# Causal attention score products, both passes: the 384-column matmuls issued in two column stretches

A Trainium2 kernel in raw Bass, reviewed for correctness before it was run.

## The reference

~~~python
import numpy as np
import jax
import jax.numpy as jnp
def _softmax(x, axis=-1):
    return jax.nn.softmax(x, axis=axis)
def _gelu(x):
    return jax.nn.gelu(x, approximate=True)
def _silu(x):
    return jax.nn.silu(x)
def _sigmoid(x):
    return jax.nn.sigmoid(x)
def _layernorm(x, axis=-1, eps=1e-05):
    m = jnp.mean(x, axis=axis, keepdims=True)
    v = jnp.var(x, axis=axis, keepdims=True)
    return (x - m) / jnp.sqrt(v + eps)
def _scatter_add(tgt, idx, src, axis=0):
    return tgt.at[idx].add(src)
def _segment_sum(src, seg, n):
    return jax.ops.segment_sum(src, seg, n)
kernel_name = 'mk_hybrid_d1_jaxref_r4_68a8c7'
def setup_inputs(seed: int=0):
    np.random.seed(seed)
    _w = jnp.asarray
    def _L0_attn_a_setup():
        import jax, jax.numpy as jnp
        import numpy as np
        THETA = 10000.0
        NUM_HEADS = 16
        def _rope_tables(seq_len, d_k, dtype):
            exponent = jnp.arange(d_k // 2, dtype=jnp.float32) * (2.0 / d_k)
            inv_freq = THETA ** (-exponent)
            pos = jnp.arange(seq_len, dtype=jnp.float32)
            angles = pos[:, None] * inv_freq[None, :]
            return (jnp.cos(angles).astype(dtype), jnp.sin(angles).astype(dtype))
        def _apply_rope(x, cos, sin):
            x1 = x[..., 0::2]
            x2 = x[..., 1::2]
            r1 = x1 * cos - x2 * sin
            r2 = x1 * sin + x2 * cos
            return jnp.stack([r1, r2], axis=-1).reshape(x.shape)
        key = jax.random.key(seed)
        ks = jax.random.split(key, 5)
        B, N, D = (2, 1024, 256)
        std = (2.0 / (D + D)) ** 0.5
        return {'x': jax.random.normal(ks[0], (B, N, D), dtype=jnp.float32), 'Wq': jax.random.normal(ks[1], (D, D), dtype=jnp.float32) * std, 'Wk': jax.random.normal(ks[2], (D, D), dtype=jnp.float32) * std, 'Wv': jax.random.normal(ks[3], (D, D), dtype=jnp.float32) * std, 'Wo': jax.random.normal(ks[4], (D, D), dtype=jnp.float32) * std}
    _L0_attn_a_in = _L0_attn_a_setup()
    def _L0_attn_b_setup():
        import jax, jax.numpy as jnp
        import numpy as np
        HEADS = 16
        DIM_HEAD = 64
        key = jax.random.key(seed)
        k1, k2, k3, k4 = jax.random.split(key, 4)
        B, T, D = (4, 256, 256)
        x = jax.random.normal(k1, (B, T, D), dtype=jnp.float32)
        w_qkv = jax.random.normal(k2, (3 * HEADS * DIM_HEAD, D), dtype=jnp.float32) * (1.0 / np.sqrt(D))
        w_out = jax.random.normal(k3, (D, HEADS * DIM_HEAD), dtype=jnp.float32) * (1.0 / np.sqrt(HEADS * DIM_HEAD))
        rel_bias = jax.random.normal(k4, (2 * 256 - 1, HEADS), dtype=jnp.float32) * 0.02
        return {'x': x, 'w_qkv': w_qkv, 'w_out': w_out, 'rel_bias': rel_bias}
    _L0_attn_b_in = _L0_attn_b_setup()
    def _L0_ffn_setup():
        import jax, jax.numpy as jnp
        import numpy as np
        CAPACITY_FACTOR = 0.5
        NUM_HEADS = 16
        key = jax.random.key(seed)
        ks = jax.random.split(key, 6)
        B, N, D = (4, 1024, 256)
        s = 1.0 / np.sqrt(D)
        return {'token_inputs': jax.random.normal(ks[0], (B, N, D), jnp.float32), 'Wg': jax.random.normal(ks[1], (D, 1), jnp.float32) * s, 'Wq': jax.random.normal(ks[2], (D, D), jnp.float32) * s, 'Wk': jax.random.normal(ks[3], (D, D), jnp.float32) * s, 'Wv': jax.random.normal(ks[4], (D, D), jnp.float32) * s, 'Wo': jax.random.normal(ks[5], (D, D), jnp.float32) * s}
    _L0_ffn_in = _L0_ffn_setup()
    _d = {'L0_attn_a_x': _L0_attn_a_in['x'], 'L0_attn_a_Wq': _L0_attn_a_in['Wq'], 'L0_attn_a_Wk': _L0_attn_a_in['Wk'], 'L0_attn_a_Wv': _L0_attn_a_in['Wv'], 'L0_attn_a_Wo': _L0_attn_a_in['Wo'], 'L0_attn_b_w_qkv': _L0_attn_b_in['w_qkv'], 'L0_attn_b_w_out': _L0_attn_b_in['w_out'], 'L0_attn_b_rel_bias': _L0_attn_b_in['rel_bias'], 'L0_ffn_Wg': _L0_ffn_in['Wg'], 'L0_ffn_Wq': _L0_ffn_in['Wq'], 'L0_ffn_Wk': _L0_ffn_in['Wk'], 'L0_ffn_Wv': _L0_ffn_in['Wv'], 'L0_ffn_Wo': _L0_ffn_in['Wo']}
    _x0 = _d['L0_attn_a_x']
    _d['L0_attn_a_x'] = jax.random.normal(jax.random.fold_in(jax.random.key(seed), 1), (8, 512, 256), dtype=_x0.dtype)
    del _x0
    return _d
def reference(L0_attn_a_x, L0_attn_a_Wq, L0_attn_a_Wk, L0_attn_a_Wv, L0_attn_a_Wo, L0_attn_b_w_qkv, L0_attn_b_w_out, L0_attn_b_rel_bias, L0_ffn_Wg, L0_ffn_Wq, L0_ffn_Wk, L0_ffn_Wv, L0_ffn_Wo):
    def _L0_attn_a_ref(x, Wq, Wk, Wv, Wo):
        import jax, jax.numpy as jnp
        import numpy as np
        THETA = 10000.0
        NUM_HEADS = 16
        def _rope_tables(seq_len, d_k, dtype):
            exponent = jnp.arange(d_k // 2, dtype=jnp.float32) * (2.0 / d_k)
            inv_freq = THETA ** (-exponent)
            pos = jnp.arange(seq_len, dtype=jnp.float32)
            angles = pos[:, None] * inv_freq[None, :]
            return (jnp.cos(angles).astype(dtype), jnp.sin(angles).astype(dtype))
        def _apply_rope(x, cos, sin):
            x1 = x[..., 0::2]
            x2 = x[..., 1::2]
            r1 = x1 * cos - x2 * sin
            r2 = x1 * sin + x2 * cos
            return jnp.stack([r1, r2], axis=-1).reshape(x.shape)
        B, N, D = x.shape
        H = NUM_HEADS
        d_k = D // H
        def proj(W):
            y = jnp.einsum('oi,bni->bno', W, x)
            return y.reshape(B, N, H, d_k).transpose(0, 2, 1, 3)
        Q, K, V = (proj(Wq), proj(Wk), proj(Wv))
        cos, sin = _rope_tables(N, d_k, x.dtype)
        Q = _apply_rope(Q, cos, sin)
        K = _apply_rope(K, cos, sin)
        scores = jnp.einsum('bhnd,bhmd->bhnm', Q, K) / jnp.sqrt(jnp.asarray(d_k, x.dtype))
        causal = jnp.tril(jnp.ones((N, N), dtype=bool))
        scores = jnp.where(causal, scores, -jnp.inf)
        attn = jax.nn.softmax(scores, axis=-1)
        out = jnp.einsum('bhnm,bhmd->bhnd', attn, V)
        out = out.transpose(0, 2, 1, 3).reshape(B, N, D)
        return jnp.einsum('oi,bni->bno', Wo, out)
    def _L0_attn_b_ref(x, w_qkv, w_out, rel_bias):
        import jax, jax.numpy as jnp
        import numpy as np
        HEADS = 16
        DIM_HEAD = 64
        b, t, _ = x.shape
        h, dh = (HEADS, DIM_HEAD)
        scale = dh ** (-0.5)
        qkv = x @ w_qkv.T
        qkv = qkv.reshape(b, t, dh, 3, h).transpose(3, 0, 4, 1, 2)
        q, k, v = (qkv[0], qkv[1], qkv[2])
        scores = jnp.einsum('bhid,bhjd->bhij', q, k) * scale
        rel = jnp.arange(t)[None, :] - jnp.arange(t)[:, None] + (t - 1)
        bias = rel_bias[rel]
        scores = scores + bias.transpose(2, 0, 1)[None]
        attn = jax.nn.softmax(scores, axis=-1)
        out = jnp.einsum('bhij,bhjd->bhid', attn, v)
        out = out.transpose(0, 2, 1, 3).reshape(b, t, h * dh)
        return out @ w_out.T
    def _L0_ffn_ref(token_inputs, Wg, Wq, Wk, Wv, Wo):
        import jax, jax.numpy as jnp
        import numpy as np
        CAPACITY_FACTOR = 0.5
        NUM_HEADS = 16
        B, N, D = token_inputs.shape
        C = int(N * CAPACITY_FACTOR)
        H = NUM_HEADS
        dh = D // H
        gate = jax.nn.sigmoid((token_inputs @ Wg)[..., 0])
        _, idx = jax.lax.top_k(gate, C)
        attn_in = jnp.take_along_axis(token_inputs, idx[..., None], axis=1)
        q = (attn_in @ Wq).reshape(B, C, H, dh)
        k = (attn_in @ Wk).reshape(B, C, H, dh)
        v = (attn_in @ Wv).reshape(B, C, H, dh)
        scores = jnp.einsum('bqhd,bkhd->bhqk', q, k) / jnp.sqrt(jnp.float32(dh))
        attn = jax.nn.softmax(scores, axis=-1)
        o = jnp.einsum('bhqk,bkhd->bqhd', attn, v).reshape(B, C, D) @ Wo
        gate_sel = jnp.take_along_axis(gate, idx, axis=1)
        out = jnp.zeros_like(token_inputs)
        out = out.at[jnp.arange(B)[:, None], idx].set(o * gate_sel[..., None])
        return out
    x = L0_attn_a_x
    x = x + _L0_attn_a_ref(_layernorm(x, axis=-1), L0_attn_a_Wq, L0_attn_a_Wk, L0_attn_a_Wv, L0_attn_a_Wo)
    x = x + _L0_ffn_ref(_layernorm(x, axis=-1), L0_ffn_Wg, L0_ffn_Wq, L0_ffn_Wk, L0_ffn_Wv, L0_ffn_Wo)
    x = x + _L0_attn_b_ref(_layernorm(x, axis=-1), L0_attn_b_w_qkv, L0_attn_b_w_out, L0_attn_b_rel_bias)
    x = x + _L0_ffn_ref(_layernorm(x, axis=-1), L0_ffn_Wg, L0_ffn_Wq, L0_ffn_Wk, L0_ffn_Wv, L0_ffn_Wo)
    return x
_drawn_inputs = setup_inputs
def setup_inputs(seed=0):
    import zlib
    import numpy as np
    out = dict(_drawn_inputs(seed))
    spreads = {}
    factors = {'L0_attn_b_rel_bias': 35.359}
    for name, (base, spread) in spreads.items():
        noise = np.random.default_rng([zlib.crc32(name.encode()), seed]).standard_normal(out[name].shape)
        drawn = base * np.exp(spread * noise) if base else spread * noise
        out[name] = jnp.asarray(drawn.astype(out[name].dtype))
    for name, factor in factors.items():
        out[name] = (out[name] * factor).astype(out[name].dtype)
    return out
~~~

## The kernel before

This version passed the check below.

Parts that the change does not touch are left out, as marked.

~~~python
from collections import namedtuple
from contextlib import ExitStack
import concourse.bass as bass
from concourse import mybir
F32 = mybir.dt.float32
BF16 = mybir.dt.bfloat16
ALU = mybir.AluOpType
ACT = mybir.ActivationFunctionType
AXIS = mybir.AxisListType
P = 128
B, T, D = 8, 512, 256
NT, NC = T // P, D // P
H = 16
DH = D // H
DB = 64
CAP = T // 2
NS = CAP // P
PAIRS = H // 2
REL = 2 * 256 - 1
BAND = T + (NT - 1) * P
EPS = 1e-5
FAR = 1e30
BANKS = 8
ROWS_HELD = 6
CONSTS = 8
SBUF_FROM, SBUF_TO = 16512, 229376
Step = namedtuple("Step", "kind s l n q", defaults=(0, 0))
Unit = namedtuple("Unit", "banks reader no freed")
Causal = namedtuple("Causal", "Qz K1 PTc xnTc mcol Vx rsums")
Gated = namedtuple("Gated", "Qzf K1f PTf pick logit_junk gate_row above tie turnedf scaledf OTf spread_t xgT of mcolf Vxf rsums z "
                   "gate rank")
UNITS = {
# ... lines 33 to 43 left out
PARTS = {"c_va": 3, "c_vb": 3, "b_val": 4, "b_y": 2}
RAISES = {
# ... lines 46 to 76 left out
WORK = {
# ... lines 78 to 129 left out
TILES = {"c_p1": 1, "c_p2": 1, "f_p1": 1, "f_p2": 1, "b_row": 2, "b_val": 4, "c_va": 3, "c_vb": 3, "f_va": 3, "f_vb": 3}
ENTRY = {"c_xt": 0.056, "b_tr": 0.056, "c_m": 0.056, "f_row": 0.056, "f_m": 0.056, "b_xt": 0.056, "f_spread": 0.0,
# ... lines 132 to 134 left out
LEAVE = {"b_row": 0.097, "b_val": 0.1, "f_p1": 0.115, "f_p2": 0.0, "f_va": 0.1, "f_vb": 0.1, "c_va": 0.1,
         "c_vb": 0.1, ("c_p1", 0): 0.02, ("c_p1", 1): 0.0, ("c_p1", 2): 0.108, ("c_p2", 0): 0.108, ("c_p2", 1): 0.0,
         ("c_p2", 2): 0.0, "rest": 0.094}
TAIL = {"pe": 0.0, "act": 0.11, "dve": 0.083, "pool": 0.03}
PE_OUT, SIGNAL, HAND_OVER = 0.22, 0.06, 0.055
STORE_LOAD, FETCH, COLUMNS = 6.5, 5.0, 4.0
SEVERAL = {"c_p1": 3, "c_p2": 3, "c_va": 3, "c_vb": 3, "b_row": 4, "b_nrm": 4, "b_tr": 4, "b_val": 4, "b_y": 2}
# ... lines 142 to 147 left out
CYCLE = 2805
PLACE = {
# ... lines 150 to 431 left out
def in_order(steps):
# ... lines 433 to 447 left out
    while ready:
# ... lines 449 to 488 left out
        if x.kind in ("c_ln", "f_ln", "b_ln"):
            xn_held = True
        if x.kind in ("c_xt", "b_xt", "f_gather"):
            xn_held = False
# ... lines 493 to 541 left out
def hybrid_kernel(nc, x_in, wqk_a, wv_a, wo_a, w_b, wo_b, band_in, wg_f, wq_f, wk_f, wv_f, wo_f,
                  cos_in, sin_in, sides_in, out):
    with ExitStack() as ctx:
# ... lines 545 to 554 left out
        def sem(name):
            return ctx.enter_context(nc.semaphore(name))
# ... lines 557 to 596 left out
        PT = sb("PT", [P, 2, 2, NT, T])
        OTb = sb("OTb", [P, PAIRS, T])
        assert at[0] - side[1] >= 4 * (10240 + 1024 + 2048)
        band = sb("band", [P, 2, 2, BAND])
        peak = sb("peak", [P, 8, 2])
        total = sb("total", [P, 8, 2])
        rtotal = sb("rtotal", [P, 8, 2])
        assert at[0] <= SBUF_TO, at[0]
        def causal_memory(i):
            def part(name, columns, shape):
                return over(side[i], columns, f"{name}{i}", shape)
            return Causal(part("Qz", 0, [P, 2, 2, T]), part("K1", 2048, [P, 2, 2, T]), part("PTc", 4096, [P, 10 * T]),
                          part("xnTc", 9216, [P, NC, T]), part("mcol", 10240, [P, 2, NT, P]) if i else mcol,
                          part("Vx", 11264, [P, NT, H, 2 * DH]) if i else Vx, rsums[i])
        def gated_memory(i):
            def part(name, columns, shape):
                return over(side[i], columns, f"{name}{i}", shape)
            two = slice(NS * i, NS * i + NS)
            return Gated(part("Qzf", 0, [P, 2, 2, CAP]), part("K1f", 1024, [P, 2, 2, CAP]),
                         part("PTf", 2048, [P, 2, 4, NS, CAP]), part("pick", 2048, [P, NT, CAP]),
                         part("logit_junk", 3072, [P, NT, D]), part("gate_row", 4096, [P, T]),
                         nc.alloc_sbuf_tensor_at(f"above{i}", [P, NT, T], BF16, offset=side[i] + 4 * 4608),
                         nc.alloc_sbuf_tensor_at(f"tie{i}", [P, NT, P], BF16, offset=side[i] + 4 * 5632),
                         part("turnedf", 6144, [P, 4, CAP]), part("scaledf", 7168, [P, NC, CAP]), part("OTf", 7680, [P, NC, CAP]),
                         part("spread_t", 8192, [P, NS, T]), part("xgT", 9216, [P, NC, CAP]), part("of", 9216, [P, NS, D]),
                         mcol[:, :, two, :], Vx[:, two], rsums[i], z[i], gate[i], rank[i])
        causal = [causal_memory(i) for i in range(2)]
        gated = [gated_memory(i) for i in range(2)]
        def memory(step):
            return {"c": causal, "f": gated}[step.kind[0]][place_of(step.s, step.l)] if step.kind[0] != "b" else None
        ps = ctx.enter_context(nc.psum_tensor("ps", [P, BANKS, T], F32))
        w_qk = sem("w_qk")
        w_rope = sem("w_rope")
        w_va = sem("w_va")
        w_sides = sem("w_sides")
        w_oa = sem("w_oa")
        w_rest = sem("w_rest")
        consts = sem("consts")
        const_step = sem("const_step")
        act_full = sem("act_full")
        act_read = sem("act_read")
        dve_full = sem("dve_full")
        dve_read = sem("dve_read")
        full_of = {"act": act_full, "dve": dve_full}
        read_by = {"act": act_read, "dve": dve_read}
        stats_done = sem("stats_done")
        mv_done = sem("mv_done")
        veps_done = sem("veps_done")
        rstd_done = sem("rstd_done")
        xn_done = sem("xn_done")
        logit_done = sem("logit_done")
        sig_exp_done = sem("sig_exp_done")
        sig_sum_done = sem("sig_sum_done")
        gate_done = sem("gate_done")
        above_done = sem("above_done")
        pick_done = sem("pick_done")
        swirl_done = sem("swirl_done")
        rope_done = sem("rope_done")
        halves_q_done = sem("halves_q_done")
        halves_k_done = sem("halves_k_done")
        chosen_done = sem("chosen_done")
        sums_done = sem("sums_done")
        scaled_done = sem("scaled_done")
        heads_done = sem("heads_done")
        top_done = sem("top_done")
        peak_done = sem("peak_done")
        exp_done = sem("exp_done")
        rtotal_done = sem("rtotal_done")
        norm_done = sem("norm_done")
        blank = [sem(f"blank{i}") for i in range(2)]
        x_loaded = [[sem(f"x_loaded{s}{i}") for i in range(2)] for s in range(2)]
        x_stored = [sem(f"x_stored{s}") for s in range(2)]
        band_loaded = [sem(f"band_loaded{i}") for i in range(2)]
        wb_loaded = [sem(f"wb_loaded{i}") for i in range(2)]
        xv = x_in.rearrange("b (t p) d -> b p t d", p=P)
        ov = out.rearrange("b (t p) d -> b p t d", p=P)
        C_P1 = {0: (0, 1), 1: (2,), 2: (3,)}
        C_P2 = {0: (0,), 1: (1,), 2: (2, 3)}
        C_PT_AT = {0: 0, 1: 4 * T, 2: 7 * T}
        def c_p1_parts(u):
            o, parts = 0, []
            for t in C_P1[u]:
                w = (t + 1) * P
                parts.append((t, o, w))
                o += w
            return parts
        def c_p2_parts(u):
            o, parts = 0, []
            for t in C_P2[u]:
                w = T - t * P
                parts.append((t, o, w))
                o += w
            return parts, o
        def pt_c(m, u):
            _, w = c_p2_parts(u)
            o = C_PT_AT[u]
            return m.PTc[:, o:o + 4 * w].rearrange("p (h n) -> p h n", h=4)
        def group(g):
            return slice(32 * g, 32 * g + 32)
        def half(e):
            return slice(DB * e, DB * e + DB)
        def tile_of(t):
            return slice(t * P, (t + 1) * P)
        def max_places(dst, e):
            return dst.rearrange("p (h r) -> p h r", r=32)[:, :, DH * (1 - e)]
        def product(o, pairs):
            for i, (w, r) in enumerate(pairs):
                last = nc.tensor.matmul(o, w, r, start=(i == 0), stop=(i == len(pairs) - 1))
            return last
        def load_x(sp, s):
            for i in range(2):
                two = slice(2 * i, 2 * i + 2)
                sp.dma_start(x[:, s % 2, two], xv[s][:, two]).then_inc(x_loaded[s % 2][i], 16)
        def layers():
            plan = Plan(whole())
            pairs = PAIRS * B
            reached = {}
            def at_least(engine, s, value):
                if value > reached.get((id(engine), s.num), 0):
                    reached[id(engine), s.num] = value
                    engine.wait_ge(s, value)
            def pair_step(kind, k, q=0):
                return Step(kind, k // PAIRS, 2, k % PAIRS, q)
            def y_step(s, l, i):
                return Step({0: "c_y", 2: "b_y"}.get(l, "f_y"), s, l, i, int(l == 2))
            def bank(step, name="o"):
                u = plan.units[step, name]
                first, last = u.banks[0], u.banks[-1]
                return ps[:, first, :] if first == last else ps[:, first:last + 1, :]
            def names(step):
                return [u[0] for u in UNITS[step.kind]]
            def last_unit(step, now):
                return plan.unit(step, now, names(step)[-1])
            def halves(m, step):
                both = (m.Qz if step.kind in ("c_q", "c_hq") else m.K1)[:, step.n]
                return both[:, 0], both[:, 1]
            def moments_of(step, i):
                if step.kind == "c_ln":
                    return plan.after("moments", step, step) - 1 + i
                return plan.after("moments", y_step(step.s, step.l - 1, i), step)
            with nc.Block(no_gpsimd_drain=True) as block:
                @block.sync
                def _(sp):
                    load_x(sp, 0)
                    sp.dma_start(wqk[:], wqk_a).then_inc(w_qk, 16)
                    for dst, src in ((cos_t, cos_in), (sin_t, sin_in)):
                        sp.dma_start(dst[:], src).then_inc(w_rope, 16)
                    sp.dma_start(wva[:], wv_a).then_inc(w_va, 16)
                    sp.dma_start(sides[:], sides_in).then_inc(w_sides, 16)
                    load_x(sp, 1)
                    sp.dma_start(woa[:], wo_a).then_inc(w_oa, 16)
                    for dst, src in ((wg, wg_f), (wqf, wq_f), (wkf, wk_f), (wvf, wv_f), (wof, wo_f), (wob, wo_b)):
                        sp.dma_start(dst[:], src).then_inc(w_rest, 16)
                    for i in range(2):
                        sp.dma_start(wb[:, i], w_b[i]).then_inc(wb_loaded[i], 16)
                        sp.dma_start(band[:, i], band_in[i]).then_inc(band_loaded[i], 16)
                    for now in plan.order:
                        kind, s, l, n, q = now
                        m = memory(now)
                        k = PAIRS * s + n
                        if kind == "b_row" and q == NT - 1 and k + 2 < pairs:
                            sp.wait_ge(dve_read, plan.unit(now, now, "o2"))
                            sp.dma_start(band[:, k % 2], band_in[(k + 2) % PAIRS]).then_inc(band_loaded[k % 2], 16)
                        if kind == "b_v" and k + 2 < pairs:
                            sp.wait_ge(act_full, plan.unit(now, now))
                            sp.dma_start(wb[:, k % 2], w_b[(k + 2) % PAIRS]).then_inc(wb_loaded[k % 2], 16)
                        if kind == "f_y" and l == 3:
                            sp.wait_ge(dve_read, plan.unit(now, now))
                            two = slice(2 * n, 2 * n + 2)
                            sp.dma_start(ov[s][:, two], x[:, s % 2, two]).then_inc(x_stored[s % 2], 16)
                            if n == 1:
                                sp.wait_ge(x_stored[s % 2], 32 * (s // 2 + 1))
# ... lines 769 to 771 left out
                def _(pool):
# ... lines 773 to 790 left out
                    g.iota(slot_row[:], pattern=[[1, CAP]], base=0, channel_multiplier=0,
                           allow_small_or_imprecise_dtypes=True).then_inc(consts, 1)
                    for i in range(NS):
                        g.iota(slot_col[:, i:i + 1], pattern=[[1, 1]], base=P * i, channel_multiplier=1,
                               allow_small_or_imprecise_dtypes=True).then_inc(consts, 1)
                    pool.wait_ge(consts, CONSTS)
                    pool.wait_ge(w_rope, 2 * 16)
# ... lines 798 to 831 left out
                def _(act):
                    a = nc.scalar
                    for now in plan.order:
# ... lines 835 to 895 left out
                        if kind == "b_tr":
                            if k >= 2:
                                at_least(act, dve_full, plan.unit(pair_step("b_val", k - 2, 3), now))
                            for e, name in enumerate(names(now)):
                                act.wait_ge(act_full, plan.unit(now, now, name))
                                a.activation(PT[:, k % 2, e, :, tile_of(q)],
                                             bank(now, name).rearrange("p (k n) -> p k n", k=NT),
                                             ACT.Copy).then_inc(act_read, 1)
                @block.vector
                def _(dve):
# ... lines 906 to 928 left out
                    for now in plan.order:
# ... lines 930 to 977 left out
                        if kind in ("c_m", "f_m"):
                            rows = [m.Qz[:, n, e, :] if kind == "c_m" else m.Qzf[:, e, n, :] for e in range(2)]
                            peaks = bank(now) if kind == "c_m" else bank(now)[:, 0:CAP]
                            for e in range(2):
# ... lines 982 to 984 left out
                        if kind in ("c_va", "c_vb") and q == 2 or kind in ("f_va", "f_vb"):
                            e = int(kind[3] == "b")
                            if kind[0] == "c":
                                w, turned, scaled, heads = T, m.K1[:, n, e], m.Qz[:, n, 0], m.Qz[:, n, 1]
                            else:
                                w, turned, scaled, heads = CAP, m.turnedf[:, 2 * n + e], m.scaledf[:, n], m.OTf[:, n]
# ... lines 991 to 1007 left out
                        if kind == "f_row":
# ... lines 1009 to 1011 left out
                            for t in range(NT):
                                v.scalar_tensor_tensor(out=m.tie[:, t, :], in0=m.gate_row[:, tile_of(t)],
                                                       scalar=m.gate[:, t:t + 1], in1=before[:], op0=ALU.is_equal,
                                                       op1=ALU.mult)
# ... lines 1016 to 1055 left out
                        if kind == "b_row":
                            if q == 0:
                                at_least(dve, band_loaded[k % 2], 16 * (k // 2 + 1))
                            if r >= ROWS_HELD:
                                old = r - ROWS_HELD
                                at_least(dve, act_full, last_unit(pair_step("b_tr", old // NT, old % NT), now))
                            lo = (NT - 1 - q) * P
                            for e, name in enumerate(("o", "o2")):
                                dve.wait_ge(dve_full, plan.unit(now, now, name))
                                v.tensor_tensor_reduce(out=probs[:, r % ROWS_HELD, e, :], in0=bank(now, name),
                                                       in1=band[:, k % 2, e, lo:lo + T], scale=1.0, scalar=-3e38,
                                                       op0=ALU.add, op1=ALU.max,
                                                       accum_out=peak[:, r % 8, e:e + 1]).then_inc(dve_read, 1)
                            dve.wait_ge(dve_read, plan.unit(now, now, "o2"))
                            v.tensor_scalar(peak[:, r % 8, :], peak[:, r % 8, :], -1.0, None,
                                            ALU.mult).then_inc(peak_done, 1)
                        if kind == "b_nrm":
                            dve.wait_ge(exp_done, plan.after("exp", Step("b_row", s, l, n, q), now))
                            v.reciprocal(rtotal[:, r % 8, :], total[:, r % 8, :]).then_inc(rtotal_done, 1)
                        if kind == "b_val" and q == 3:
                            v.tensor_copy(OTb[:, n, :], bank(now)).then_inc(dve_read, 1)
                        if kind in ("c_y", "f_y") or kind == "b_y" and q == 1:
                            two = x[:, s % 2, 2 * n:2 * n + 2, :]
                            v.tensor_tensor(two, two, bank(now).rearrange("p (t d) -> p t d", t=2),
                                            ALU.add).then_inc(dve_read, 1)
                            if kind != "f_y" or l < 3:
                                dve.wait_ge(dve_read, plan.unit(now, now))
                                moments(s, n, plan.after("moments", now, now))
                @block.tensor
                def _(pe):
                    te = nc.tensor
                    def room(now, name="o"):
                        for reader, no in sorted(plan.units[now, name].freed.items()):
                            at_least(pe, read_by[reader], no)
                    def full(last, now, name="o"):
                        last.then_inc(full_of[plan.units[now, name].reader], 1)
                    def read(now, step):
                        assert plan.ahead(step, now)
                        reader, no = plan.emptied(step)
                        at_least(pe, read_by[reader], no)
                    def sums(o, parts, count, some=None):
                        for k in some or range(count):
                            for j in range(2):
                                w, r = parts(j, k)
                                last = te.matmul(o[:, j * D:(j + 1) * D], w, r, start=(k == 0 and j == 0),
                                                 stop=(k == count - 1 and j == 1))
                        return last
                    for now in plan.order:
                        kind, s, l, n, q = now
                        m = memory(now)
                        if kind not in UNITS:
                            continue
                        if len(UNITS[kind]) == 1:
                            o = bank(now)
                        if kind in ("c_xt", "b_xt"):
                            ln = Step(kind[0] + "_ln", s, l)
                            at_least(pe, consts, CONSTS)
                            for i in range(2):
                                pe.wait_ge(xn_done, plan.after("xn", ln, now) - 1 + i)
                                for c, name in enumerate(names(now)):
                                    room(now, name)
                                    for t in range(2 * i, 2 * i + 2):
                                        last = te.transpose(bank(now, name)[:, tile_of(t)], xn[:, t, tile_of(c)], ident[:])
                                    if i == 1:
                                        full(last, now, name)
                            continue
                        if kind in ("c_q", "c_k"):
                            read(now, Step("c_xt", s, l))
                            at_least(pe, w_qk, 16)
                            room(now)
                            col = n * P + (D if kind == "c_k" else 0)
                            last = product(o, [(wqk[:, c, col:col + P], m.xnTc[:, c, :]) for c in range(NC)])
                        if kind == "c_v":
                            read(now, Step("c_xt", s, l))
                            at_least(pe, w_va, 16)
                            room(now)
                            for j in range(2):
                                last = product(o[:, j * D:(j + 1) * D], [(m.xnTc[:, c, tile_of(2 * n + j)], wva[:, c, :])
                                                                         for c in range(NC)])
                        if kind == "c_p1":
                            c, e = n // 2, n % 2
                            at_least(pe, halves_q_done, plan.after("halves_q", Step("c_hq", s, l, c), now))
                            at_least(pe, halves_k_done, plan.after("halves_k", Step("c_hk", s, l, c), now))
                            parts = c_p1_parts(q)
                            for name in names(now):
                                room(now, name)
                            o = [bank(now, name) for name in names(now)]
                            for t, at_, w in parts:
                                for h in range(4):
                                    last = te.matmul(o[h][:, at_:at_ + w], m.Qz[group(h), c, e, tile_of(t)],
                                                     m.K1[group(h), c, e, 0:w], start=True, stop=True)
                                    if t == parts[-1][0]:
                                        full(last, now, names(now)[h])
                            continue
                        if kind == "c_m":
                            for e in range(2):
                                read(now, Step("c_p1", s, l, 2 * n + e, 2))
                            room(now)
                            for t in range(NT):
                                last = te.transpose(o[:, tile_of(t)], m.mcol[:, n, t, :], ident[:])
                        if kind == "c_p2":
                            c, e = n // 2, n % 2
                            read(now, Step("c_m", s, l, c))
                            parts = c_p2_parts(q)[0]
                            for name in names(now):
                                room(now, name)
                            o = [bank(now, name) for name in names(now)]
                            for t, at_, w in parts:
                                for h in range(4):
                                    last = te.matmul(o[h][:, at_:at_ + w], m.K1[group(h), c, e, tile_of(t)],
                                                     m.Qz[group(h), c, e, t * P:T], start=True, stop=True)
                                    if t == parts[-1][0]:
                                        full(last, now, names(now)[h])
                            continue
                        if kind in ("c_va", "c_vb"):
                            e = int(kind == "c_vb")
                            for i in range(2):
                                read(now, Step("c_v", s, l, i))
                            pe.wait_ge(chosen_done, plan.after("chosen", Step("c_p2", s, l, 2 * n + e, q), now))
                            if q == 0:
                                room(now)
                            for t, at_, w in c_p2_parts(q)[0]:
                                for h in range(4):
                                    last = te.matmul(o[group(h), t * P:T], m.Vx[:, t, 8 * n + 2 * h + e, :],
                                                     pt_c(m, q)[:, h, at_:at_ + w], start=(t == 0), stop=(t == NT - 1))
                            if q < 2:
                                continue
                        if kind == "c_y":
                            pe.wait_ge(heads_done, max(plan.after("heads", Step("c_vb", s, l, i, 2), now) for i in range(2)))
                            at_least(pe, w_oa, 16)
                            room(now)
                            last = sums(o, lambda j, g: (m.Qz[:, g, 1, tile_of(2 * n + j)], woa[:, g, :]), NC)
                        if kind == "f_row":
                            pe.wait_ge(gate_done, plan.after("gate", Step("f_gate", s, l), now))
                            room(now)
                            for t in range(NT):
                                last = te.transpose(o[:, tile_of(t)], m.gate[:, t:t + 1].to_broadcast([P, P]), ident[:])
                        if kind == "f_rank":
                            pe.wait_ge(above_done, plan.after("above", Step("f_row", s, l), now))
                            room(now)
                            for i in range(NT):
                                last = product(o[:, i:i + 1], [(m.tie[:, i, :], ones[:, 0:1])] +
                                               [(m.above[:, t, tile_of(i)], ones[:, 0:1]) for t in range(NT)])
                        if kind == "f_spread":
                            pe.wait_ge(above_done, plan.after("above", Step("f_row", s, l), now))
                            room(now)
                            for t in range(NT):
                                last = te.matmul(o, ones[:], m.above[:, t, :], start=(t == 0), stop=(t == NT - 1))
                                if t == 0:
                                    for i in range(NT):
                                        te.matmul(o[:, tile_of(i)], ones[:], m.tie[:, i, :], start=False, stop=False)
                        if kind == "f_gather":
                            pe.wait_ge(pick_done, plan.after("pick", Step("f_rank", s, l), now))
                            room(now)
                            for c in range(NC):
                                last = product(o[:, c * CAP:(c + 1) * CAP], [(xn[:, t, tile_of(c)], m.pick[:, t, :])
                                                                             for t in range(NT)])
                        if kind in ("f_q", "f_k"):
                            read(now, Step("f_gather", s, l))
                            room(now)
                            w = wqf if kind == "f_q" else wkf
                            at_least(pe, w_rest, 6 * 16)
                            for h in range(2):
                                last = product(o[:, h * CAP:(h + 1) * CAP], [(w[:, c, tile_of(h)], m.xgT[:, c, :])
                                                                             for c in range(NC)])
                        if kind == "f_v":
                            read(now, Step("f_gather", s, l))
                            at_least(pe, w_rest, 6 * 16)
                            room(now)
                            for j in range(NS):
                                last = product(o[:, j * D:(j + 1) * D], [(m.xgT[:, c, tile_of(j)], wvf[:, c, :])
                                                                         for c in range(NC)])
                        if kind == "f_p1":
                            c, e = n // 2, n % 2
                            read(now, Step("f_q", s, l))
                            read(now, Step("f_k", s, l))
                            for name in names(now):
                                room(now, name)
                            o = [bank(now, name) for name in names(now)]
                            for t in range(NS):
                                for h in range(4):
                                    last = te.matmul(o[h][:, t * CAP:(t + 1) * CAP], m.Qzf[group(h), e, c, tile_of(t)],
                                                     m.K1f[group(h), e, c, :], start=True, stop=True)
                                    if t == NS - 1:
                                        full(last, now, names(now)[h])
                            continue
                        if kind == "f_m":
                            for e in range(2):
                                read(now, Step("f_p1", s, l, 2 * n + e))
                            room(now)
                            for t in range(NS):
                                last = te.transpose(o[:, tile_of(t)], m.mcolf[:, n, t, :], ident[:])
                        if kind == "f_p2":
                            c, e = n // 2, n % 2
                            read(now, Step("f_m", s, l, c))
                            for name in names(now):
                                room(now, name)
                            o = [bank(now, name) for name in names(now)]
                            for t in range(NS):
                                for h in range(4):
                                    last = te.matmul(o[h][:, t * CAP:(t + 1) * CAP], m.K1f[group(h), e, c, tile_of(t)],
                                                     m.Qzf[group(h), e, c, :], start=True, stop=True)
                                    if t == NS - 1:
                                        full(last, now, names(now)[h])
                            continue
                        if kind in ("f_va", "f_vb"):
# ... lines 1262 to 1265 left out
                            for t in range(NS):
                                for h in range(4):
                                    last = te.matmul(o[group(h), 0:CAP], m.Vxf[:, t, 8 * n + 2 * h + e, :],
                                                     m.PTf[:, e, h, t, :], start=(t == 0), stop=(t == NS - 1))
                        if kind == "f_o":
                            pe.wait_ge(heads_done, max(plan.after("heads", Step("f_vb", s, l, i), now) for i in range(2)))
                            room(now)
                            last = sums(o, lambda j, g: (m.OTf[:, g, tile_of(j)], wof[:, g, :]), NC)
                        if kind == "f_y":
                            read(now, Step("f_o", s, l))
                            at_least(pe, dve_read, plan.unit(Step("f_spread", s, l), now))
                            room(now)
                            last = sums(o, lambda j, g: (m.spread_t[:, g, tile_of(2 * n + j)], m.of[:, g, :]), NS)
                        k = PAIRS * s + n
                        r = k * NT + q
# ... lines 1281 to 1286 left out
                        if kind == "b_v":
                            read(now, Step("b_xt", s, l))
                            room(now)
                            for t in range(NT):
                                last = product(o[:, tile_of(t)], [(xnT[:, c, tile_of(t)], wb[:, k % 2, c, 2, :])
                                                                  for c in range(NC)])
                        if kind == "b_row":
                            read(now, Step("b_q", s, l, n))
                            read(now, Step("b_k", s, l, n))
                            for e, name in enumerate(("o", "o2")):
                                room(now, name)
                                full(te.matmul(bank(now, name), QT2[half(e), k % 2, tile_of(q)], KT2[half(e), k % 2, :],
                                               start=True, stop=True), now, name)
                            continue
                        if kind == "b_tr":
                            pe.wait_ge(norm_done, plan.after("norm", Step("b_nrm", s, l, n, q), now))
                            for e, name in enumerate(names(now)):
                                room(now, name)
                                for t in range(NT):
                                    last = te.transpose(bank(now, name)[:, tile_of(t)],
                                                        probs[:, r % ROWS_HELD, e, tile_of(t)], ident[:])
                                full(last, now, name)
                            continue
                        if kind == "b_val":
# ... lines 1311 to 1314 left out
                            for e in range(2):
                                last = te.matmul(o[half(e), :], Vb[:, k % 3, q, half(e)], PT[:, k % 2, e, q, :],
                                                 start=(q == 0), stop=(q == NT - 1))
                            if q < NT - 1:
                                continue
                        if kind == "b_y":
                            if q == 0:
                                read(now, Step("b_val", s, l, PAIRS - 1, 3))
                                room(now)
                            last = sums(o, lambda j, g: (OTb[:, g, tile_of(2 * n + j)], wob[:, g, :]), PAIRS,
                                        range(PAIRS // 2 * q, PAIRS // 2 * (q + 1)))
                            if q == 0:
# ... lines 1327 to 1329 left out
def kernel(L0_attn_a_x, L0_attn_a_Wq, L0_attn_a_Wk, L0_attn_a_Wv, L0_attn_a_Wo, L0_attn_b_w_qkv, L0_attn_b_w_out,
# ... lines 1331 to 1341 left out
    cos2 = np.ascontiguousarray(np.tile(cos.T, (P // DH, 1)))
    sin2 = np.ascontiguousarray(np.tile(sin.T, (P // DH, 1)))
# ... lines 1344 to 1372 left out
    aps = [nc.dram_tensor(k, a.shape, mybir.dt.from_np(a.dtype), kind="ExternalInput").ap() for k, a in ins.items()]
    out = nc.dram_tensor("out", (B, T, D), F32, kind="ExternalOutput").ap()
# ... lines 1375 to 1378 left out
~~~

## The change

The causal layer computes its scores twice: once in `c_p1` for the row peaks and once, transposed, in `c_p2` for the exponentials. Where one product is 384 columns wide, the new helper `stretches` cuts it into two matmuls of 192 columns with the same stationary operand and adjacent output columns. Products of 128, 256 and 512 columns remain one instruction. Each bank still raises its full semaphore once, on the last matmul that writes it.

~~~diff
--- before.py
+++ after.py
@@ -679,8 +679,10 @@
                 w = (t + 1) * P
                 parts.append((t, o, w))
                 o += w
             return parts
+        def stretches(w):
+            return [(0, w // 2), (w // 2, w)] if w == 3 * P else [(0, w)]
         def c_p2_parts(u):
             o, parts = 0, []
             for t in C_P2[u]:
                 w = T - t * P
@@ -1141,10 +1143,11 @@
                                 room(now, name)
                             o = [bank(now, name) for name in names(now)]
                             for t, at_, w in parts:
                                 for h in range(4):
-                                    last = te.matmul(o[h][:, at_:at_ + w], m.Qz[group(h), c, e, tile_of(t)],
-                                                     m.K1[group(h), c, e, 0:w], start=True, stop=True)
+                                    for lo, hi in stretches(w):
+                                        last = te.matmul(o[h][:, at_ + lo:at_ + hi], m.Qz[group(h), c, e, tile_of(t)],
+                                                         m.K1[group(h), c, e, lo:hi], start=True, stop=True)
                                     if t == parts[-1][0]:
                                         full(last, now, names(now)[h])
                             continue
                         if kind == "c_m":
@@ -1161,10 +1164,11 @@
                                 room(now, name)
                             o = [bank(now, name) for name in names(now)]
                             for t, at_, w in parts:
                                 for h in range(4):
-                                    last = te.matmul(o[h][:, at_:at_ + w], m.K1[group(h), c, e, tile_of(t)],
-                                                     m.Qz[group(h), c, e, t * P:T], start=True, stop=True)
+                                    for lo, hi in stretches(w):
+                                        last = te.matmul(o[h][:, at_ + lo:at_ + hi], m.K1[group(h), c, e, tile_of(t)],
+                                                         m.Qz[group(h), c, e, t * P + lo:t * P + hi], start=True, stop=True)
                                     if t == parts[-1][0]:
                                         full(last, now, names(now)[h])
                             continue
                         if kind in ("c_va", "c_vb"):
~~~

## The check

The check is the build for the chip, then a run in the instruction-level simulator with its race detector on. The run must end, and the outputs must be finite and agree with the reference within bounds. The ways it can end:

A. it passes
B. a data race: two accesses to the same memory (SBUF, PSUM or DRAM) that nothing orders, a PSUM bank conflict among them
C. a semaphore race: a wait that different increments can meet, or an increment or clear that is not ordered with a wait and can change what the wait sees
D. deadlock or hang: instructions wait on each other for ever, whether the build finds the cycle, the simulator stops, or the run times out
E. NaN or inf turns up in an output or on the way
F. wrong values: finite, but they differ from the reference by more than the check allows
G. a read of memory that was never written or still holds another tile's data, or an access out of bounds
H. the build refuses the kernel: no space, an operand or instruction that the hardware rules do not allow, or a check of the builder such as low-precision accumulation
I. the chip stops the program with an error

## The review, before the run

**Which products are cut.** `stretches(w)` returns two ranges only for `w == 3 * P`, that is 384. In `c_p1_parts`, u=0 gives widths 128 and 256, u=1 gives 384 (t=2) and u=2 gives 512. In `c_p2_parts`, u=0 gives 512, u=1 gives 384 (t=1) and u=2 gives 256 and 128. So only q=1 of each kind changes, and `at_` is 0 in both cases.

**Indices, `c_p1`, t=2.** The outputs are columns 0:192 and 192:384, and the moving operand is `K1[group(h), c, e, 0:192]` then `192:384`. Together they cover the old `0:w`, with no overlap or gap.

**Indices, `c_p2`, t=1.** The moving slices are `t * P + lo:t * P + hi`, which are 128:320 and 320:512, the old `t * P:T`. For uncut widths `hi` is w = T - t*P, so the slice still ends at T. The stationary operand stays [32, 128], and each output is [128, 192] inside one 512-column bank. In fp32 the second output starts at byte 768, which is aligned.

**PSUM written-bits.** This place deserves the least trust. The second stretch has `start=True` in the bank that the first has just written. By the Trainium skill's PSUM page, such a matmul clears the bits over the bank and the quadrants written, but not the data. That would harm only a group still accumulating there. Each stretch is complete with `start=True, stop=True`, and nothing later adds onto its columns. The version that passed already does this: `c_p1` q=0 writes 0:128 and then 128:384 of each `o[h]`, `c_p2` q=2 writes 256 and then 128 columns, and `f_p1` writes two tiles per bank.

**Semaphore counts.** `if t == parts[-1][0]: full(last, now, names(now)[h])` stands outside the `lo, hi` loop. There is one increment per head and bank, as before, so the values of `act_full` and `dve_full` from `plan.unit` still match. `last` is the second stretch, and matmuls complete in program order, so the increment covers both halves. An increment before the second half would have been a race, but the indentation rules it out.

**Banks reused.** `room(now, name)` for all four names still runs before the first matmul of the unit. Both stretches follow that wait, so neither can overwrite a bank that its reader has not emptied.

**Row tiles.** Head h reads `group(h)`, partitions 32h to 32h+31, and writes its own `o[h]`. Two successive stretches use the same row tile and bank. Different row tiles still write the separate outputs they wrote before, so no new bank conflict between row tiles appears.

**Operands overwritten later.** `K1` and `Qz` become scratch at `c_va`/`c_vb` q=2 (`turned`, `scaled`, `heads`), and `c_m` names `Qz` rows as well. The tensor work whose completion DVE waits for stands after these products in the tensor queue. The added instructions sit at the same points in that queue, so the same later completions cover them. The waits before the reads (`halves_q_done`, `halves_k_done`, `read(now, Step("c_m", s, l, c))`) are unchanged.

**Deadlock.** `plan.order` and every wait target are unchanged. The added matmuls wait for nothing of their own and raise nothing unless they are last. The planner does not take the instruction count from these loops, so its asserts see the same values.

**Names.** `stretches` is defined in `hybrid_kernel` beside `c_p1_parts` and is visible inside `pe`. The `lo` of `b_row` belongs to the vector function. Both changed branches end in `continue`, so `lo`, `hi` and `last` do not leak into later work.

**Numerics.** Each output element is the same 32-term contraction of the same operands. Splitting the free dimension does not change the sum, and the second pass sees the same peaks.

**Cost.** There are 4 extra matmuls per changed unit, each repeating a stationary load. This affects time only.

Chances: A 0.95, B 0.01, C 0.005, D 0.005, E 0.005, F 0.01, G 0.005, H 0.01, I 0.0.

Forecast: A

## The result

The version passed the check. It also gave the right result on a Trainium2 chip.

## Which parts matter

Each of these was run through the same check:

- the change without its part at lines 1145 to 1146 (from `last = te.matmul(o[h][:, at_:at_ + w], m.Qz[group(h), c, e, tile_of(t)`) of the kernel before: passed the check
- the change without its part at lines 1165 to 1166 (from `last = te.matmul(o[h][:, at_:at_ + w], m.K1[group(h), c, e, tile_of(t)`) of the kernel before: passed the check

## Why

The change holds because it divides only the free dimension of two products. Every wait and every increment stays where it was.

**Coverage of the columns.** `stretches(w)` cuts only at `w == 3 * P`, giving (0, 192) and (192, 384). That width occurs once in each pass: t=2 in `c_p1` and t=1 in `c_p2`, both at q=1 with `at_` 0.
- In `c_p1` the moving operand becomes `m.K1[group(h), c, e, lo:hi]`, which covers the old `0:w`.
- In `c_p2` it becomes `t * P + lo:t * P + hi`, that is 128:320 and 320:512, which covers the old `t * P:T`.
- Outputs land at `at_ + lo:at_ + hi`, so the 384 columns are each written once.

Two slips would have broken this; neither was run. Leaving `t * P` out of the `c_p2` operand would have paired keys of tile 1 with queries 0 to 383, which gives wrong values. Starting both outputs at `at_`, as in `at_:at_ + hi - lo`, would have written the second stretch over the first and left columns 192 to 383 with old or unwritten data.

**Two starts in one bank.** The second stretch carries `start=True` in the bank the first has just filled. By the Trainium skill's page "PSUM — Partial Sum Buffer", such a matmul clears written-bits over the bank and the quadrants written, and leaves the data. A cleared bit does harm only if a later matmul is to add onto those columns. Here each stretch ends its own group with `start=True, stop=True`, and the 32-row contraction is finished in one instruction. The passing version before already did the same in `c_p1` q=0, which writes 128 and then 256 columns of one bank. The accumulating products of `c_va`, with `start=(t == 0)`, were not cut. Issuing a second `start=True` while a group in the same bank and quadrants is still to be added to would lose part of the sum (not run).

**The signal.** `full(last, now, names(now)[h])` stands after the inner loop, under `if t == parts[-1][0]:`. It runs once per head and bank, on the second stretch. The skill's page on TensorE says matmuls complete in program order, so that increment covers the first stretch as well. One indentation step further in, it would have run twice per bank. The counts that `plan.unit` predicts would then have been passed early, and the reader released before the second half was written (not run).

**Room and row tiles.** `room(now, name)` for all four names precedes the first matmul of the unit, so neither stretch can reach a bank before its reader has emptied it. Both stretches of head h use `group(h)` and `o[h]`, so different row tiles still write separate outputs.

**What the runs decide.** The full change passed the check and was right on the chip. Each half passed alone: once with the `c_p1` products uncut and once with the `c_p2` products uncut. So neither cut depends on the other, and neither hides a fault of the other.

**What is not settled.** The runs do not show whether the cut saves or costs time. Much of the vector engine's code that later reuses `K1` and `Qz`, and the planner itself, are among the lines left out. The order of that reuse is therefore supported by the passing runs more than by lines that can be read above.

## On a chip

The result states that this version was also right on a Trainium2 chip, so the values are not in doubt for that run. Run time on the chip is left open, since no timing is shown. The skill's PSUM page warns that one group's start clearing another's bits gives wrong numbers without an error on the chip; by the code this does not arise, as each stretch completes its own product.

## The review in hindsight

The forecast was right. The deciding step was in the written-bits paragraph: "Each stretch is complete with `start=True, stop=True`, and nothing later adds onto its columns", backed by the older `c_p1` q=0, which already put two starts in one bank. The second deciding step was that the `full` line "stands outside the `lo, hi` loop", which keeps one increment per bank.

Two passages are firmer than the lines above allow. "The planner does not take the instruction count from these loops" speaks of code that is left out. The paragraph on operands overwritten later also relies on vector-engine waits that are mostly left out. The passing runs are consistent with both, and the conclusion does not suffer.

## What to carry to other kernels

When one matmul is cut along its free dimension, check that output and moving slices shift together, including any base offset such as `t * P`. Then check that the completion increment still fires once, on the last piece. Where each piece carries a start flag, check that each piece is a finished product and that no other group in the same bank and quadrants is still accumulating; a start there makes that group lose part of its sum, as the PSUM page states. An earlier line of the same kernel that already does the same thing, and passed, is good evidence.
